# A change to a kernel

A Trainium2 kernel in raw Bass. Each change is traced through the code before it is run; then its result is given, and at the end why.

## The inputs

From the reference program:

~~~python
kernel_name = 'mk_gnn_preln_d1_gnn_r8_65d0c7'
_drawn_inputs = setup_inputs
def setup_inputs(seed: int=0):
    np.random.seed(seed)
    _w = jnp.asarray
    def _rec_inputs():
        import jax
        import jax.numpy as jnp
        _gk = jax.random.key(seed)
        x = -0.0001006 + 1 * jax.random.normal(jax.random.fold_in(_gk, 1), (12500, 96), jnp.float32)
        src = jax.random.randint(jax.random.fold_in(_gk, 2), (200000,), 0, 12500, jnp.int32)
        dst = jnp.minimum((12500 * jax.random.uniform(jax.random.fold_in(_gk, 3), (200000,)) ** 2.0).astype(jnp.int32), 99999)
        _o = jnp.argsort(dst, stable=True)
        src = src[_o]
        dst = dst[_o]
        edge_attr_32 = 0.000196303 + 1.00016 * jax.random.normal(jax.random.fold_in(_gk, 11), (200000, 32), jnp.float32)
        return (x, src, dst, edge_attr_32)
    x, src, dst, edge_attr_32 = _rec_inputs()
    def _L0_gnn_setup():
        import jax, jax.numpy as jnp
        import numpy as np
        N, E = (6250, 100000)
        DIN = DOUT = 96
        DE = 32
        def _egnn_conv(x, src, dst, edge_attr, W_msg, W_edge, W_root, b):
            msg = x[src] @ W_msg + edge_attr @ W_edge
            agg = jax.ops.segment_max(msg, dst, num_segments=x.shape[0])
            agg = jnp.where(jnp.isneginf(agg), 0.0, agg)
            return agg + x @ W_root + b
        key = jax.random.key(seed)
        ks = jax.random.split(key, 10)
        rn = lambda k, sh, sc: jax.random.normal(k, sh, jnp.float32) * sc
        return {'X': rn(ks[0], (N, DIN), 1.0), 'edge_index': jax.random.randint(ks[1], (2, E), 0, N, jnp.int32), 'edge_attr': rn(ks[2], (E, DE), 1.0), 'W1_msg': rn(ks[3], (DIN, DOUT), DIN ** (-0.5)), 'W1_edge': rn(ks[4], (DE, DOUT), DE ** (-0.5)), 'W1_root': rn(ks[5], (DIN, DOUT), DIN ** (-0.5)), 'b1': jnp.zeros((DOUT,), jnp.float32), 'W2_msg': rn(ks[6], (DOUT, DOUT), DOUT ** (-0.5)), 'W2_edge': rn(ks[7], (DE, DOUT), DE ** (-0.5)), 'W2_root': rn(ks[8], (DOUT, DOUT), DOUT ** (-0.5)), 'b2': jnp.zeros((DOUT,), jnp.float32)}
    _L0_gnn_all = _L0_gnn_setup()
    _L0_gnn_in = {k: v for k, v in _L0_gnn_all.items() if k in ('W1_msg', 'W1_edge', 'W1_root', 'b1', 'W2_msg', 'W2_edge', 'W2_root', 'b2')}
    del _L0_gnn_all
    return {'x': x, 'src': src, 'dst': dst, 'edge_attr_32': edge_attr_32, 'L0_gnn_W1_msg': _L0_gnn_in['W1_msg'], 'L0_gnn_W1_edge': _L0_gnn_in['W1_edge'], 'L0_gnn_W1_root': _L0_gnn_in['W1_root'], 'L0_gnn_b1': _L0_gnn_in['b1'], 'L0_gnn_W2_msg': _L0_gnn_in['W2_msg'], 'L0_gnn_W2_edge': _L0_gnn_in['W2_edge'], 'L0_gnn_W2_root': _L0_gnn_in['W2_root'], 'L0_gnn_b2': _L0_gnn_in['b2']}
def setup_inputs(seed=0):
    import zlib
    import numpy as np
    out = dict(_drawn_inputs(seed))
    spreads = {'L0_gnn_b1': (0.0, 0.267), 'L0_gnn_b2': (0.0, 0.376)}
    factors = {}
    for name, (base, spread) in spreads.items():
        noise = np.random.default_rng([zlib.crc32(name.encode()), seed]).standard_normal(out[name].shape)
        drawn = base * np.exp(spread * noise) if base else spread * noise
        out[name] = jnp.asarray(drawn.astype(out[name].dtype))
    for name, factor in factors.items():
        out[name] = (out[name] * factor).astype(out[name].dtype)
    return out
~~~

## The kernel

This version passes the check below.

~~~python
from contextlib import ExitStack
import numpy as np
import concourse.bass as bass
from concourse import mybir
ALU = mybir.AluOpType
ACT = mybir.ActivationFunctionType
AX = mybir.AxisListType
F32 = mybir.dt.float32
BF16 = mybir.dt.bfloat16
I32 = mybir.dt.int32
P = 128
TPB = 4
BLOCK = P * TPB
PAIR = 2 * BLOCK
EPS = 1e-5
SLOPE = 0.01
BIG = 3.3895313892515355e38
def cdiv(a, b):
    return -(-a // b)
def wait(eng, sem, value):
    if isinstance(value, int) and value <= 0:
        return
    eng.wait_ge(sem, value)
def build(nc, x, src_t, dst_t, dst_run, ea_t, weights, out, N, E):
    D = x.shape[1]
    DE = ea_t.shape[1]
    NBLK = x.shape[0] // BLOCK
    NCOL = NBLK * TPB
    EBLK = ea_t.shape[0]
    ECOL = EBLK * TPB
    ITERS = (EBLK - 3) // 4
    LAST_TILES = cdiv(E - (EBLK - 1) * BLOCK, P)
    assert EBLK == 4 * ITERS + 3 and NBLK % 2 == 1 and D == 96 and DE == 32 and NCOL <= P
    NPAIR = cdiv(EBLK, 2)
    GROUP = [(0, 3)] + [(a, min(a + 8, NBLK)) for a in range(3, NBLK, 8)]
    LAST_P = (N - (NBLK - 1) * BLOCK) // TPB
    assert N % TPB == 0
    y_table = nc.dram_tensor("y_table", (NBLK * BLOCK, D), F32, kind="Internal").ap()
    run_table = nc.dram_tensor("run_table", (NPAIR * PAIR, D), F32, kind="Internal").ap()
    mask_table = nc.dram_tensor("mask_table", (EBLK * BLOCK,), BF16, kind="Internal").ap()
    x_v = x.rearrange("(a p t) d -> p a t d", p=P, t=TPB)
    y_v = y_table.rearrange("(a p t) d -> a p (t d)", p=P, t=TPB)
    out_v = out[0:(NBLK - 1) * BLOCK].rearrange("(a p t) d -> a p (t d)", p=P, t=TPB)
    out_last = out[(NBLK - 1) * BLOCK:N].rearrange("(p t) d -> p (t d)", t=TPB)
    run_v = run_table.rearrange("(q p t) d -> q p (t d)", p=P, t=2 * TPB)
    mask_store = mask_table.rearrange("(p c) -> p c", p=P)
    mask_load = mask_table.rearrange("(o e) -> o e", o=1)
    dst_len = EBLK * BLOCK
    dst_prev = dst_run[0:dst_len].rearrange("(p c) -> p c", p=P)
    dst_cur = dst_run[1:dst_len + 1].rearrange("(p c) -> p c", p=P)
    ea_v = ea_t.rearrange("b f e -> (b f) e")
    with ExitStack() as ctx:
        def sb(name, shape, dt):
            return ctx.enter_context(nc.sbuf_tensor(name, shape, dt))
        def banks(name, n):
            return ctx.enter_context(nc.psum_tensor(name, [P, n, BLOCK], F32))
        def sem(name):
            return ctx.enter_context(nc.semaphore(name))
        x_sb = sb("x_sb", [P, NCOL, D], F32)
        root = sb("root", [P, NCOL, D], F32)
        has_edge = sb("has_edge", [P, NCOL], F32)
        end_row = sb("end_row", [P, NCOL], I32)
        ident = sb("ident", [P, P], F32)
        below = sb("below", [P, P], F32)
        ones = sb("ones", [P, P], F32)
        big_row = sb("big_row", [1, D], BF16)
        w_node = [sb(f"w_node{k}", [D + 1, 2 * D], F32) for k in range(2)]
        w_edge = [sb(f"w_edge{k}", [P, D], F32) for k in range(2)]
        dst_p = sb("dst_p", [P, ECOL], BF16)
        dst_c = sb("dst_c", [P, ECOL], BF16)
        dst_a = sb("dst_a", [P, ECOL], I32)
        dst_b = sb("dst_b", [P, ECOL], I32)
        dst_i = sb("dst_i", [P, ECOL], I32)
        mask_sb = sb("mask_sb", [P, ECOL], BF16)
        iota_row = sb("iota_row", [P, P], F32)
        iota_part = sb("iota_part", [P, 1], F32)
        moments = sb("moments", [P, NCOL, 6], F32)
        mean = sb("mean", [P, NCOL], F32)
        diff = sb("diff", [P, NCOL], F32)
        square = sb("square", [P, NCOL], F32)
        std = sb("std", [P, NCOL], F32)
        var = sb("var", [P, NCOL], F32)
        rstd = sb("rstd", [P, NCOL], F32)
        eps = sb("eps", [P, 1], F32)
        feat = [sb(f"feat{s}", [P, TPB, D], F32) for s in range(2)]
        feat_t = [sb(f"feat_t{s}", [D + 1, BLOCK], F32) for s in range(2)]
        y_sb = [sb(f"y_sb{s}", [P, TPB, D], F32) for s in range(2)]
        agg = [sb(f"agg{s}", [P, TPB, D], F32) for s in range(2)]
        work = sb("work", [P, TPB, D], F32)
        idx = [sb(f"idx{p}", [P, 2 * TPB], I32) for p in range(2)]
        ea_sb = sb("ea_sb", [P, BLOCK], F32)
        mask_row = [sb(f"mask_row{p}", [1, PAIR], BF16) for p in range(2)]
        rows = [sb(f"rows{s}", [P, TPB, D], F32) for s in range(4)]
        mask_all = [sb(f"mask_all{b}", [D, BLOCK], BF16) for b in range(2)]
        run = [sb(f"run{b}", [D, BLOCK], F32) for b in range(2)]
        run_rows = [sb(f"run_rows{p}", [P, 2 * TPB, D], F32) for p in range(2)]
        hot_p = [sb(f"hot_p{b}", [P, TPB, P], BF16) for b in range(2)]
        hot_c = [sb(f"hot_c{b}", [P, TPB, NCOL], BF16) for b in range(2)]
        deg = sb("deg", [P, NCOL], F32)
        deg_sum = sb("deg_sum", [P, NBLK], F32)
        through = sb("through", [P, NBLK], F32)
        before = sb("before", [P, NBLK], F32)
        upto = sb("upto", [P, NCOL], F32)
        end_e = sb("end_e", [P, NCOL], I32)
        end_x = sb("end_x", [P, NCOL], I32)
        end_y = sb("end_y", [P, NCOL], I32)
        pair_a, pair_b, pair_c = (banks(n, 2) for n in ("pair_a", "pair_b", "pair_c"))
        ps_count = banks("ps_count", 1)[:, 0, :]
        ps_iota = banks("ps_iota", 1)[:, 0, :]
        ps_msg = ps_turn = [pair_a[:, b, :] for b in range(2)]
        ps_mask = [pair_b[:, b, :] for b in range(2)]
        ps_back = [pair_c[:, b, :] for b in range(2)]
        ps_node = [v[:, :, 0:4 * D].rearrange("p h (t d) -> p h t d", t=2) for v in (pair_b, pair_c)]
        s_x = [sem(f"x_loaded{g}") for g in range(len(GROUP))]
        s_weights = sem("weights_loaded")
        s_dst_runs = sem("dst_runs_loaded")
        s_dst_tiles = sem("dst_tiles_loaded")
        s_iota = sem("iota_made")
        s_const = sem("constants_made")
        s_mask = sem("mask_steps")
        s_mask_stored = sem("mask_stored")
        s_split = sem("dst_split_steps")
        s_moments = sem("moments_made")
        s_stat = sem("statistics_steps")
        s_std = sem("std_made")
        s_rstd = sem("rstd_made")
        s_deg = sem("degree_steps")
        s_deg_sums = sem("degree_sums_made")
        s_fin = sem("output_made")
        s_out = [sem(f"output_stored{s}") for s in range(2)]
        class Nodes:
            def __init__(self, k):
                self.feat_ready = sem(f"feat_ready{k}")
                self.turned = sem(f"turned{k}")
                self.turn_copied = sem(f"turn_copied{k}")
                self.projected = sem(f"projected{k}")
                self.y_copied = sem(f"y_copied{k}")
                self.root_copied = sem(f"root_copied{k}")
                self.y_stored = [sem(f"y_stored{k}_{s}") for s in range(2)]
        class Edges:
            def __init__(self, k):
                self.idx_loaded = [sem(f"idx_loaded{k}_{p}") for p in range(2)]
                self.ea_loaded = [sem(f"ea_loaded{k}_{p}") for p in range(2)]
                self.gathered = [sem(f"gathered{k}_{s}") for s in range(4)]
                self.mask_spread = sem(f"mask_spread{k}")
                self.mask_copied = sem(f"mask_copied{k}")
                self.messages = sem(f"messages{k}")
                self.hot_ready = sem(f"hot_ready{k}")
                self.hot_used = sem(f"hot_used{k}")
                self.scanned = sem(f"scanned{k}")
                self.back = sem(f"back{k}")
                self.back_copied = sem(f"back_copied{k}")
                self.run_stored = [sem(f"run_stored{k}_{p}") for p in range(2)]
                self.end_gathered = [sem(f"end_gathered{k}_{s}") for s in range(2)]
                self.node_steps = sem(f"node_steps{k}")
        POOL_CONSTANTS = 5
        WEIGHT_LOADS = 2 * 7
        STATISTICS_STEPS = 6
        DEGREE_STEPS = 16
        nodes = [Nodes(k) for k in range(2)]
        edges = [Edges(k) for k in range(2)]
        def over_group(eng, step, a0, a1):
            if a0 == 0:
                for a in range(3):
                    step(a, a % 2, a // 2)
                a0 = 3
            if a0 < a1:
                with eng.Fori(a0 // 2, a1 // 2) as i:
                    step(i * 2 + 1, 1, i)
                    step(i * 2 + 2, 0, i + 1)
        def over_nodes(eng, step):
            over_group(eng, step, 0, NBLK)
        def over_edges(eng, step):
            for p in range(2):
                step(0, p, [TPB, TPB])
            with eng.Fori(1, ITERS) as i:
                for p in range(2):
                    step(i, p, [TPB, TPB])
            step(ITERS, 0, [TPB, TPB])
            step(ITERS, 1, [LAST_TILES])
        PAIRS_OF = [cdiv(NPAIR, 2), NPAIR // 2]
        BLOCKS_OF = [cdiv(NBLK, 2), NBLK // 2]
        def columns(v, a):
            return v[:, bass.ds(a * TPB, TPB)]
        block = ctx.enter_context(nc.Block())
        @block.sync
        def _(sp):
            def store_y(k):
                def step(a, s, u):
                    wait(sp, nodes[k].y_copied, a + 1)
                    sp.dma_start(y_v[bass.ds(a, 1)].rearrange("o p f -> (o p) f"),
                                 y_sb[s][:].rearrange("p t d -> p (t d)")).then_inc(nodes[k].y_stored[s], 16)
                return step
            def load_edges(k):
                m = edges[k]
                def step(i, p, tiles):
                    q, n, w = i * 2 + p, i * 4 + 2 * p, len(tiles)
                    for b in range(2):
                        wait(sp, m.gathered[2 * p + b], i * (16 * TPB))
                    sp.dma_start(idx[p][:], src_t[bass.ds(q, 1)].rearrange("o p t -> (o p) t")
                                 ).then_inc(m.idx_loaded[p], 16)
                    wait(sp, m.messages, n - 2)
                    sp.dma_start(ea_sb[2 * p * DE:(2 * p + w) * DE, :],
                                 ea_v[bass.ds(n * DE, w * DE), :]).then_inc(m.ea_loaded[p], 16)
                    sp.dma_start(mask_row[p][:, 0:w * BLOCK],
                                 mask_load[:, bass.ds(n * BLOCK, w * BLOCK)]).then_inc(m.ea_loaded[p], 16)
                return step
            def store_out(a, s, u):
                wait(sp, s_fin, a + 1)
                sp.dma_start(out_v[bass.ds(a, 1)].rearrange("o p f -> (o p) f"),
                             y_sb[s][:].rearrange("p t d -> p (t d)")).then_inc(s_out[s], 16)
            for g, (a0, a1) in enumerate(GROUP):
                sp.dma_start(x_sb[:, TPB * a0:TPB * a1, :].rearrange("p (a t) d -> p a (t d)", t=TPB),
                             x_v[:, a0:a1].rearrange("p a t d -> p a (t d)")).then_inc(s_x[g], 16)
                if g == 1:
                    sp.dma_start(dst_b[:], dst_prev).then_inc(s_dst_runs, 16)
                    sp.dma_start(dst_a[:], dst_cur).then_inc(s_dst_runs, 16)
            sp.dma_start(dst_i[:], dst_t).then_inc(s_dst_tiles, 16)
            over_group(sp, store_y(0), *GROUP[0])
            sp.wait_ge(s_mask, 2)
            sp.dma_start(mask_store, mask_sb[:]).then_inc(s_mask_stored, 16)
            over_group(sp, store_y(0), GROUP[0][1], NBLK)
            sp.wait_ge(s_mask_stored, 16)
            over_edges(sp, load_edges(0))
            over_nodes(sp, store_y(1))
            over_edges(sp, load_edges(1))
            over_group(sp, store_out, 0, NBLK - 2)
            store_out(NBLK - 2, 1, NBLK // 2 - 1)
            sp.wait_ge(s_fin, NBLK)
            sp.dma_start(out_last, y_sb[0][0:LAST_P].rearrange("p t d -> p (t d)")).then_inc(s_out[0], 16)
            for s in range(2):
                sp.wait_ge(s_out[s], 16 * BLOCKS_OF[s])
        @block.gpsimd
        def _(pool):
            def gather(dst, table, index):
                return pool.indirect_dma_start(out=dst, out_offset=None, in_=table,
                                               in_offset=bass.IndirectOffsetOnAxis(ap=index, axis=0))
            def gather_edges(k):
                m = edges[k]
                def step(i, p, tiles):
                    for b, count in enumerate(tiles):
                        s = 2 * p + b
                        if b == 0:
                            wait(pool, m.idx_loaded[p], i * 16 + 16)
                        wait(pool, m.messages, i * 4 + s - 3)
                        pool.nop(nofuse=True)
                        for t in range(count):
                            gather(rows[s][:, t, :], y_table, idx[p][:, t + TPB * b:t + TPB * b + 1]
                                   ).then_inc(m.gathered[s], 16)
                return step
            def gather_ends(k):
                m = edges[k]
                for p in range(2):
                    pool.wait_ge(m.run_stored[p], 16 * PAIRS_OF[p])
                pool.wait_ge(s_deg, DEGREE_STEPS)
                for a in range(NBLK):
                    wait(pool, m.node_steps, (2 + k) * (a - 2) + 1)
                    for t in range(TPB):
                        c = a * TPB + t
                        gather(agg[a % 2][:, t, :], run_table, end_row[:, c:c + 1]).then_inc(m.end_gathered[a % 2], 16)
            pool.iota(iota_row[:], [[1, P]], base=0, channel_multiplier=0,
                      allow_small_or_imprecise_dtypes=True).then_inc(s_iota, 1)
            pool.iota(iota_part[:], [[0, 1]], base=0, channel_multiplier=1,
                      allow_small_or_imprecise_dtypes=True).then_inc(s_iota, 1)
            pool.memset(ones[:], 1.0).then_inc(s_iota, 1)
            pool.memset(big_row[:], BIG).then_inc(s_iota, 1)
            pool.memset(eps[:], EPS).then_inc(s_iota, 1)
            for k in range(2):
                for s in range(2):
                    pool.wait_ge(nodes[k].y_stored[s], 16 * BLOCKS_OF[s])
                over_edges(pool, gather_edges(k))
                gather_ends(k)
        @block.tensor
        def _(pe):
            def project(k):
                m = nodes[k]
                def step(a, s, u):
                    wait(pe, m.feat_ready, a + 1)
                    wait(pe, m.turn_copied, a - 1)
                    for t in range(TPB):
                        mm = pe.transpose(ps_turn[s][0:D, t * P:(t + 1) * P], feat[s][:, t, :], ident[:])
                    mm.then_inc(m.turned, 1)
                    wait(pe, m.turn_copied, a + 1)
                    wait(pe, m.y_copied, a - 1)
                    wait(pe, m.root_copied, a - 1)
                    for t in range(TPB):
                        mm = pe.matmul(ps_node[s][:, t // 2, t % 2, :], feat_t[s][:, t * P:(t + 1) * P],
                                       w_node[k][:], start=True, stop=True)
                    mm.then_inc(m.projected, 1)
                return step
            def form_messages(k):
                m = edges[k]
                def step(i, p, tiles):
                    for b, count in enumerate(tiles):
                        n, w, s = i * 4 + 2 * p + b, count * P, 2 * p + b
                        if b == 0:
                            wait(pe, m.ea_loaded[p], i * 32 + 32)
                        wait(pe, m.mask_copied, n - 1)
                        pe.matmul(ps_mask[b][0:D, 0:w], big_row[:], mask_row[p][:, b * BLOCK:b * BLOCK + w],
                                  start=True, stop=True).then_inc(m.mask_spread, 1)
                        wait(pe, m.scanned, n - 1)
                        wait(pe, m.gathered[s], i * (16 * TPB) + 16 * count)
                        for t in range(count):
                            pe.matmul(ps_msg[b][0:D, t * P:(t + 1) * P], rows[s][:, t, :], ident[:],
                                      is_transpose=True, start=(t == 0), stop=False)
                        pe.matmul(ps_msg[b][0:D, 0:w], w_edge[k][s * DE:(s + 1) * DE, :],
                                  ea_sb[s * DE:(s + 1) * DE, 0:w], start=False, stop=True).then_inc(m.messages, 1)
                    if k == 0:
                        for b, count in enumerate(tiles):
                            n = i * 4 + 2 * p + b
                            wait(pe, m.hot_ready, n + 1)
                            for t in range(count):
                                first = isinstance(n, int) and n == 0 and t == 0
                                last = isinstance(n, int) and n == EBLK - 1 and t == count - 1
                                mm = pe.matmul(ps_count[:, 0:NCOL], hot_p[b][:, t, :], hot_c[b][:, t, :],
                                               start=first, stop=last, skip_group_check=True)
                            mm.then_inc(m.hot_used, 1)
                    for b, count in enumerate(tiles):
                        n = i * 4 + 2 * p + b
                        wait(pe, m.scanned, n + 1)
                        wait(pe, m.back_copied, n - 1)
                        for t in range(count):
                            mm = pe.transpose(ps_back[b][:, t * D:(t + 1) * D], run[b][:, t * P:(t + 1) * P],
                                              ident[0:D, 0:D])
                        mm.then_inc(m.back, 1)
                return step
            pe.wait_ge(s_const, 7)
            pe.wait_ge(s_iota, POOL_CONSTANTS)
            pe.wait_ge(s_weights, 16 * WEIGHT_LOADS)
            for k in range(2):
                over_nodes(pe, project(k))
                pe.wait_ge(nodes[k].y_copied, NBLK)
                pe.wait_ge(nodes[k].root_copied, NBLK)
                over_edges(pe, form_messages(k))
                if k == 0:
                    pe.wait_ge(s_deg, 2)
                    pe.matmul(ps_iota[:, 0:NBLK], below[:], deg_sum[:], start=True, stop=True)
                    pe.matmul(ps_iota[:, P:P + NBLK], ones[:], deg_sum[:], start=True,
                              stop=True).then_inc(s_deg_sums, 1)
        @block.scalar
        def _(act):
            def project(k):
                m = nodes[k]
                def step(a, s, u):
                    wait(act, m.turned, a + 1)
                    wait(act, m.projected, a - 1)
                    act.activation(feat_t[s][0:D, :], ps_turn[s][0:D, :], ACT.Relu if k == 0 else ACT.Copy
                                   ).then_inc(m.turn_copied, 1)
                    wait(act, m.projected, a + 1)
                    wait(act, m.y_stored[s], u * 16)
                    act.activation(y_sb[s][:].rearrange("p (h t) d -> p h t d", h=2), ps_node[s][:, :, :, 0:D],
                                   ACT.Copy).then_inc(m.y_copied, 1)
                    act.activation(columns(root, a).rearrange("p (h t) d -> p h t d", h=2),
                                   ps_node[s][:, :, :, D:2 * D], ACT.Copy).then_inc(m.root_copied, 1)
                return step
            def move_edges(k):
                m = edges[k]
                def step(i, p, tiles):
                    for b, count in enumerate(tiles):
                        n, w = i * 4 + 2 * p + b, count * P
                        wait(act, m.mask_spread, n + 1)
                        wait(act, m.scanned, n - 1)
                        act.activation(mask_all[b][:, 0:w], ps_mask[b][0:D, 0:w], ACT.Copy
                                       ).then_inc(m.mask_copied, 1)
                    wait(act, m.run_stored[p], i * 16)
                    for b, count in enumerate(tiles):
                        n = i * 4 + 2 * p + b
                        wait(act, m.back, n + 1)
                        act.activation(run_rows[p][:, b * TPB:b * TPB + count, :],
                                       ps_back[b][:, 0:count * D].rearrange("p (t d) -> p t d", d=D),
                                       ACT.Copy).then_inc(m.back_copied, 1)
                    wait(act, m.back_copied, i * 4 + 2 * p + len(tiles))
                    act.dma_start(run_v[bass.ds(i * 2 + p, 1)].rearrange("o p f -> (o p) f"),
                                  run_rows[p][:].rearrange("p t d -> p (t d)")).then_inc(m.run_stored[p], 16)
                return step
            for k, (w_msg, w_e, w_root, bias) in enumerate(weights):
                act.dma_start(w_node[k][0:D, 0:D], w_msg).then_inc(s_weights, 16)
                act.dma_start(w_node[k][0:D, D:2 * D], w_root).then_inc(s_weights, 16)
                act.dma_start(w_node[k][D:D + 1, D:2 * D], bias.rearrange("(o d) -> o d", o=1)).then_inc(s_weights, 16)
                for r in range(4):
                    act.dma_start(w_edge[k][r * DE:(r + 1) * DE, :], w_e).then_inc(s_weights, 16)
            def deviation(g):
                a0, a1 = GROUP[g]
                act.wait_ge(s_stat, STATISTICS_STEPS * (g + 1))
                act.activation(std[:, TPB * a0:TPB * a1], var[:, TPB * a0:TPB * a1], ACT.Sqrt,
                               bias=eps[:, 0:1]).then_inc(s_std, 1)
            act.wait_ge(s_iota, POOL_CONSTANTS)
            deviation(0)
            for g, (a0, a1) in enumerate(GROUP):
                if g + 1 < len(GROUP):
                    deviation(g + 1)
                over_group(act, project(0), a0, a1)
            over_edges(act, move_edges(0))
            over_nodes(act, project(1))
            over_edges(act, move_edges(1))
        @block.vector
        def _(dve):
            def chain(sm):
                done = [0]
                def step(ins):
                    done[0] += 1
                    ins.then_inc(sm, 1)
                    dve.wait_ge(sm, done[0])
                return step
            def normalise(a, s, u):
                wait(dve, nodes[0].turned, a - 1)
                for t in range(TPB):
                    c = a * TPB + t
                    ins = dve.tensor_scalar(feat[s][:, t, :], x_sb[:, bass.ds(c, 1), :].rearrange("p o d -> p (o d)"),
                                            mean[:, bass.ds(c, 1)], rstd[:, bass.ds(c, 1)], ALU.subtract, ALU.mult)
                ins.then_inc(nodes[0].feat_ready, 1)
            def scan(k):
                m = edges[k]
                def step(i, p, tiles):
                    for b, count in enumerate(tiles):
                        n, w = i * 4 + 2 * p + b, count * P
                        if k == 0:
                            wait(dve, m.hot_used, n - 1)
                            for hot, of, size in ((hot_p, dst_p, P), (hot_c, dst_c, NCOL)):
                                shape = [P, count, size]
                                ins = dve.tensor_tensor(
                                    hot[b][:, 0:count, :],
                                    ps_iota[:, 0:size].unsqueeze(1).to_broadcast(shape),
                                    of[:, bass.ds(n * TPB, count)].unsqueeze(2).to_broadcast(shape), ALU.is_equal)
                            ins.then_inc(m.hot_ready, 1)
                        wait(dve, m.messages, n + 1)
                        wait(dve, m.mask_copied, n + 1)
                        wait(dve, m.back, n - 1)
                        wait(dve, m.scanned, n)
                        first = isinstance(n, int) and n == 0
                        dve.tensor_tensor_scan(run[b][:, 0:w], mask_all[b][:, 0:w], ps_msg[b][0:D, 0:w],
                                               0.0 if first else run[1 - b][:, BLOCK - 1:BLOCK],
                                               ALU.min, ALU.max).then_inc(m.scanned, 1)
                return step
            def find_ends():
                link = chain(s_deg)
                c_all = ps_count[:, 0:NCOL]
                link(dve.tensor_copy(deg[:], c_all))
                link(dve.tensor_reduce(deg_sum[:], c_all.rearrange("p (a t) -> p a t", t=TPB), AX.X, ALU.add))
                dve.wait_ge(s_deg_sums, 1)
                total = ps_iota[:, P:P + NBLK]
                link(dve.tensor_tensor_scan(through[:], ones[:, 0:NBLK], total, 0.0, ALU.mult, ALU.add))
                link(dve.tensor_tensor(through[:], through[:], total, ALU.subtract))
                link(dve.tensor_tensor(before[:], through[:], ps_iota[:, 0:NBLK], ALU.add))
                deg_v = deg[:].rearrange("p (a t) -> p a t", t=TPB)
                upto_v = upto[:].rearrange("p (a t) -> p a t", t=TPB)
                for t in range(TPB):
                    link(dve.tensor_tensor(upto_v[:, :, t], before[:] if t == 0 else upto_v[:, :, t - 1],
                                           deg_v[:, :, t], ALU.add))
                link(dve.tensor_scalar(end_e[:], upto[:], -1.0, 0.0, ALU.add, ALU.max))
                link(dve.tensor_scalar(has_edge[:], deg[:], 1.0, None, ALU.min))
                link(dve.tensor_scalar(end_x[:], end_e[:], P - 1, 3, ALU.bitwise_and, ALU.logical_shift_left))
                link(dve.tensor_scalar(end_y[:], end_e[:], 7, 7, ALU.logical_shift_right, ALU.bitwise_and))
                link(dve.tensor_scalar(end_e[:], end_e[:], 10, 10, ALU.logical_shift_right, ALU.logical_shift_left))
                link(dve.tensor_tensor(end_x[:], end_x[:], end_y[:], ALU.bitwise_or))
                link(dve.tensor_tensor(end_row[:], end_x[:], end_e[:], ALU.bitwise_or))
            def finish(k):
                m, steps = edges[k], 2 + k
                def step(a, s, u):
                    wait(dve, m.end_gathered[s], u * (16 * TPB) + 16 * TPB)
                    wait(dve, nodes[1].feat_ready if k == 0 else s_fin, a)
                    shape = [P, TPB, D]
                    dve.tensor_tensor(work[:], agg[s][:], columns(has_edge, a).unsqueeze(2).to_broadcast(shape),
                                      ALU.mult).then_inc(m.node_steps, 1)
                    wait(dve, m.node_steps, a * steps + 1)
                    dve.tensor_tensor(work[:], work[:], columns(root, a), ALU.add).then_inc(m.node_steps, 1)
                    wait(dve, m.node_steps, a * steps + 2)
                    if k == 0:
                        wait(dve, nodes[1].turned, a - 1)
                    ins = dve.scalar_tensor_tensor(out=feat[s][:], in0=work[:], scalar=SLOPE, in1=work[:],
                                                   op0=ALU.mult, op1=ALU.max)
                    if k == 0:
                        ins.then_inc(nodes[1].feat_ready, 1)
                    else:
                        ins.then_inc(m.node_steps, 1)
                        wait(dve, m.node_steps, a * steps + 3)
                        wait(dve, s_out[s], u * 16)
                        dve.tensor_tensor(y_sb[s][:], feat[s][:], columns(x_sb, a), ALU.add).then_inc(s_fin, 1)
                return step
            for s in range(2):
                dve.memset(feat_t[s][D:D + 1, :], 1.0).then_inc(s_const, 1)
                dve.memset(w_node[s][D:D + 1, 0:D], 0.0).then_inc(s_const, 1)
            dve.wait_ge(s_iota, POOL_CONSTANTS)
            dve.tensor_scalar(ident[:], iota_row[:], iota_part[:, 0:1], None, ALU.is_equal).then_inc(s_const, 1)
            dve.tensor_scalar(below[:], iota_row[:], iota_part[:, 0:1], None, ALU.is_gt).then_inc(s_const, 1)
            dve.tensor_copy(ps_iota[:, 0:P], iota_row[:]).then_inc(s_const, 1)
            stat_link = chain(s_stat)
            def statistics(g):
                a0, a1 = GROUP[g]
                dve.wait_ge(s_x[g], 16)
                with dve.Fori(a0, a1) as a:
                    for t in range(TPB):
                        ins = dve.bn_stats(moments[:, bass.ds(a * TPB + t, 1), :].rearrange("p o f -> p (o f)"),
                                           x_sb[:, bass.ds(a * TPB + t, 1), :].rearrange("p o d -> p (o d)"))
                    ins.then_inc(s_moments, 1)
                dve.wait_ge(s_moments, a1)
                cols = slice(TPB * a0, TPB * a1)
                mom = moments[:, cols, :]
                mean_e, m2_e, mean_o, m2_o = (mom[:, :, f] for f in (1, 2, 4, 5))
                mn, df, sq, vr = (v[:, cols] for v in (mean, diff, square, var))
                stat_link(dve.tensor_tensor(mn, mean_e, mean_o, ALU.add))
                stat_link(dve.tensor_scalar(mn, mn, 0.5, None, ALU.mult))
                stat_link(dve.tensor_tensor(df, mean_e, mean_o, ALU.subtract))
                stat_link(dve.scalar_tensor_tensor(out=sq, in0=df, scalar=0.25, in1=df, op0=ALU.mult, op1=ALU.mult))
                stat_link(dve.tensor_tensor(vr, m2_e, m2_o, ALU.add))
                stat_link(dve.scalar_tensor_tensor(out=vr, in0=vr, scalar=1.0 / D, in1=sq, op0=ALU.mult, op1=ALU.add))
            statistics(0)
            for g, (a0, a1) in enumerate(GROUP):
                if g + 1 < len(GROUP):
                    statistics(g + 1)
                cols = slice(TPB * a0, TPB * a1)
                dve.wait_ge(s_std, g + 1)
                dve.reciprocal(rstd[:, cols], std[:, cols]).then_inc(s_rstd, 1)
                dve.wait_ge(s_rstd, g + 1)
                over_group(dve, normalise, a0, a1)
                if g == 0:
                    dve.wait_ge(s_dst_runs, 32)
                    dve.tensor_tensor(mask_sb[:], dst_b[:], dst_a[:], ALU.is_equal).then_inc(s_mask, 1)
                    dve.wait_ge(s_mask, 1)
                    dve.tensor_scalar(mask_sb[:], mask_sb[:], 2.0, -1.0, ALU.mult, ALU.add).then_inc(s_mask, 1)
            dve.wait_ge(s_dst_tiles, 16)
            dve.wait_ge(s_mask_stored, 16)
            link = chain(s_split)
            link(dve.tensor_scalar(dst_a[:], dst_i[:], 2, P - 1, ALU.logical_shift_right, ALU.bitwise_and))
            link(dve.tensor_copy(dst_p[:], dst_a[:]))
            link(dve.tensor_scalar(dst_b[:], dst_i[:], 9, 2, ALU.logical_shift_right, ALU.logical_shift_left))
            link(dve.tensor_scalar(dst_a[:], dst_i[:], TPB - 1, None, ALU.bitwise_and))
            link(dve.tensor_tensor(dst_c[:], dst_a[:], dst_b[:], ALU.add))
            over_edges(dve, scan(0))
            dve.wait_ge(edges[0].hot_used, EBLK)
            find_ends()
            over_nodes(dve, finish(0))
            over_edges(dve, scan(1))
            over_nodes(dve, finish(1))
def kernel(**inputs):
    import concourse.bacc as bacc
    from concourse.bass_utils import run_bass_kernel_spmd
    a = {n: np.ascontiguousarray(v) for n, v in inputs.items()}
    x, src, dst, ea = a["x"], a["src"], a["dst"], a["edge_attr_32"]
    N, D = x.shape
    E, DE = ea.shape
    nblk, eblk = cdiv(N, BLOCK), cdiv(E, BLOCK)
    npair = cdiv(eblk, 2)
    x_pad = np.zeros((nblk * BLOCK, D), x.dtype)
    x_pad[:N] = x
    src_pad = np.zeros(npair * PAIR, src.dtype)
    src_pad[:E] = src
    dst_run = np.full(1 + eblk * BLOCK, N, dst.dtype)
    dst_run[0] = -1
    dst_run[1:E + 1] = dst
    ea_pad = np.zeros((eblk * BLOCK, DE), ea.dtype)
    ea_pad[:E] = ea
    arrays = {
        "x_pad": x_pad,
        "src_tiles": np.ascontiguousarray(src_pad.reshape(npair, 2 * TPB, P).transpose(0, 2, 1)),
        "dst_tiles": np.ascontiguousarray(dst_run[1:].reshape(eblk * TPB, P).T),
        "dst_run": dst_run,
        "edge_attr_t": np.ascontiguousarray(ea_pad.reshape(eblk, BLOCK, DE).transpose(0, 2, 1)),
    }
    names = [[f"L0_gnn_{w}" for w in (f"W{k}_msg", f"W{k}_edge", f"W{k}_root", f"b{k}")] for k in (1, 2)]
    arrays |= {n: a[n] for layer in names for n in layer}
    nc = bacc.Bacc("TRN2", target_bir_lowering=False, num_devices=1)
    aps = {n: nc.dram_tensor(n, v.shape, mybir.dt.from_np(v.dtype), kind="ExternalInput").ap()
           for n, v in arrays.items()}
    out = nc.dram_tensor("out", (N, D), F32, kind="ExternalOutput").ap()
    build(nc, aps["x_pad"], aps["src_tiles"], aps["dst_tiles"], aps["dst_run"], aps["edge_attr_t"],
          [[aps[n] for n in layer] for layer in names], out, N, E)
    r = run_bass_kernel_spmd(nc, [{n: v for n, v in arrays.items()}], core_ids=[0])
    return r.results[0]["out"]
~~~

## The check

Each version is built for the chip and then run in the instruction-level simulator with its race detector on. The run must end, and the outputs must be finite and agree with the reference within bounds. A version can fail by a data race, a semaphore race, a deadlock, NaN or inf, wrong values, a read of memory that it has not written, or a refusal by the build. The simulator fills memory that was never written with NaN and refuses most reads of bytes that still belong to an earlier tile.

## Change 1, to the kernel above

~~~diff
--- before.py
+++ after.py
@@ -32,7 +32,8 @@
     LAST_TILES = cdiv(E - (EBLK - 1) * BLOCK, P)
     assert EBLK == 4 * ITERS + 3 and NBLK % 2 == 1 and D == 96 and DE == 32 and NCOL <= P
     NPAIR = cdiv(EBLK, 2)
-    GROUP = [(0, 3)] + [(a, min(a + 8, NBLK)) for a in range(3, NBLK, 8)]
+    GROUP_MAX = 6
+    GROUP = [(0, 3)] + [(a, min(a + GROUP_MAX, NBLK)) for a in range(3, NBLK, GROUP_MAX)]
     LAST_P = (N - (NBLK - 1) * BLOCK) // TPB
     assert N % TPB == 0
     y_table = nc.dram_tensor("y_table", (NBLK * BLOCK, D), F32, kind="Internal").ap()
@@ -74,12 +75,10 @@
         mask_sb = sb("mask_sb", [P, ECOL], BF16)
         iota_row = sb("iota_row", [P, P], F32)
         iota_part = sb("iota_part", [P, 1], F32)
-        moments = sb("moments", [P, NCOL, 6], F32)
         mean = sb("mean", [P, NCOL], F32)
-        diff = sb("diff", [P, NCOL], F32)
-        square = sb("square", [P, NCOL], F32)
+        square = [sb(f"square{j}", [P, TPB * GROUP_MAX, D], F32) for j in range(2)]
+        square_sum = sb("square_sum", [P, NCOL], F32)
         std = sb("std", [P, NCOL], F32)
-        var = sb("var", [P, NCOL], F32)
         rstd = sb("rstd", [P, NCOL], F32)
         eps = sb("eps", [P, 1], F32)
         feat = [sb(f"feat{s}", [P, TPB, D], F32) for s in range(2)]
@@ -112,7 +111,7 @@
         ps_back = [pair_c[:, b, :] for b in range(2)]
         ps_node = [v[:, :, 0:4 * D].rearrange("p h (t d) -> p h t d", t=2) for v in (pair_b, pair_c)]
         s_x = [sem(f"x_loaded{g}") for g in range(len(GROUP))]
-        s_weights = sem("weights_loaded")
+        s_weights = [sem(f"weights_loaded{k}") for k in range(2)]
         s_dst_runs = sem("dst_runs_loaded")
         s_dst_tiles = sem("dst_tiles_loaded")
         s_iota = sem("iota_made")
@@ -120,8 +119,11 @@
         s_mask = sem("mask_steps")
         s_mask_stored = sem("mask_stored")
         s_split = sem("dst_split_steps")
-        s_moments = sem("moments_made")
-        s_stat = sem("statistics_steps")
+        s_sum = sem("sums_made")
+        s_mean = sem("means_made")
+        s_centered = sem("centered")
+        s_squared = sem("squared")
+        s_square_sum = sem("square_sums_made")
         s_std = sem("std_made")
         s_rstd = sem("rstd_made")
         s_deg = sem("degree_steps")
@@ -154,8 +156,7 @@
                 self.end_gathered = [sem(f"end_gathered{k}_{s}") for s in range(2)]
                 self.node_steps = sem(f"node_steps{k}")
         POOL_CONSTANTS = 5
-        WEIGHT_LOADS = 2 * 7
-        STATISTICS_STEPS = 6
+        WEIGHT_LOADS = 7
         DEGREE_STEPS = 16
         nodes = [Nodes(k) for k in range(2)]
         edges = [Edges(k) for k in range(2)]
@@ -182,6 +183,8 @@
         BLOCKS_OF = [cdiv(NBLK, 2), NBLK // 2]
         def columns(v, a):
             return v[:, bass.ds(a * TPB, TPB)]
+        def columns_of(g):
+            return slice(TPB * GROUP[g][0], TPB * GROUP[g][1])
         block = ctx.enter_context(nc.Block())
         @block.sync
         def _(sp):
@@ -272,22 +275,30 @@
                 gather_ends(k)
         @block.tensor
         def _(pe):
-            def project(k):
+            def turn(k, a, s):
                 m = nodes[k]
+                wait(pe, m.feat_ready, a + 1)
+                wait(pe, m.turn_copied, a - 1)
+                for t in range(TPB):
+                    mm = pe.transpose(ps_turn[s][0:D, t * P:(t + 1) * P], feat[s][:, t, :], ident[:])
+                mm.then_inc(m.turned, 1)
+            def project(k, a, s):
+                m = nodes[k]
+                wait(pe, m.turn_copied, a + 1)
+                wait(pe, m.y_copied, a - 1)
+                wait(pe, m.root_copied, a - 1)
+                for t in range(TPB):
+                    mm = pe.matmul(ps_node[s][:, t // 2, t % 2, :], feat_t[s][:, t * P:(t + 1) * P],
+                                   w_node[k][:], start=True, stop=True)
+                mm.then_inc(m.projected, 1)
+            def turn_and_project(k):
                 def step(a, s, u):
-                    wait(pe, m.feat_ready, a + 1)
-                    wait(pe, m.turn_copied, a - 1)
-                    for t in range(TPB):
-                        mm = pe.transpose(ps_turn[s][0:D, t * P:(t + 1) * P], feat[s][:, t, :], ident[:])
-                    mm.then_inc(m.turned, 1)
-                    wait(pe, m.turn_copied, a + 1)
-                    wait(pe, m.y_copied, a - 1)
-                    wait(pe, m.root_copied, a - 1)
-                    for t in range(TPB):
-                        mm = pe.matmul(ps_node[s][:, t // 2, t % 2, :], feat_t[s][:, t * P:(t + 1) * P],
-                                       w_node[k][:], start=True, stop=True)
-                    mm.then_inc(m.projected, 1)
-                return step
+                    turn(k, a + 1, 1 - s)
+                    project(k, a, s)
+                turn(k, 0, 0)
+                over_group(pe, step, 0, NBLK - 2)
+                step(NBLK - 2, 1, None)
+                project(k, NBLK - 1, 0)
             def form_messages(k):
                 m = edges[k]
                 def step(i, p, tiles):
@@ -326,9 +337,9 @@
                 return step
             pe.wait_ge(s_const, 7)
             pe.wait_ge(s_iota, POOL_CONSTANTS)
-            pe.wait_ge(s_weights, 16 * WEIGHT_LOADS)
             for k in range(2):
-                over_nodes(pe, project(k))
+                pe.wait_ge(s_weights[k], 16 * WEIGHT_LOADS)
+                turn_and_project(k)
                 pe.wait_ge(nodes[k].y_copied, NBLK)
                 pe.wait_ge(nodes[k].root_copied, NBLK)
                 over_edges(pe, form_messages(k))
@@ -339,20 +350,32 @@
                               stop=True).then_inc(s_deg_sums, 1)
         @block.scalar
         def _(act):
-            def project(k):
+            def copy_turned(k, a, s):
                 m = nodes[k]
+                wait(act, m.turned, a + 1)
+                wait(act, m.projected, a - 1)
+                act.activation(feat_t[s][0:D, :], ps_turn[s][0:D, :], ACT.Relu if k == 0 else ACT.Copy
+                               ).then_inc(m.turn_copied, 1)
+            def copy_projected(k, a, s, u):
+                m = nodes[k]
+                wait(act, m.projected, a + 1)
+                wait(act, m.y_stored[s], u * 16)
+                act.activation(y_sb[s][:].rearrange("p (h t) d -> p h t d", h=2), ps_node[s][:, :, :, 0:D],
+                               ACT.Copy).then_inc(m.y_copied, 1)
+                act.activation(columns(root, a).rearrange("p (h t) d -> p h t d", h=2),
+                               ps_node[s][:, :, :, D:2 * D], ACT.Copy).then_inc(m.root_copied, 1)
+            def copy_nodes(k, between=None):
                 def step(a, s, u):
-                    wait(act, m.turned, a + 1)
-                    wait(act, m.projected, a - 1)
-                    act.activation(feat_t[s][0:D, :], ps_turn[s][0:D, :], ACT.Relu if k == 0 else ACT.Copy
-                                   ).then_inc(m.turn_copied, 1)
-                    wait(act, m.projected, a + 1)
-                    wait(act, m.y_stored[s], u * 16)
-                    act.activation(y_sb[s][:].rearrange("p (h t) d -> p h t d", h=2), ps_node[s][:, :, :, 0:D],
-                                   ACT.Copy).then_inc(m.y_copied, 1)
-                    act.activation(columns(root, a).rearrange("p (h t) d -> p h t d", h=2),
-                                   ps_node[s][:, :, :, D:2 * D], ACT.Copy).then_inc(m.root_copied, 1)
-                return step
+                    copy_turned(k, a + 1, 1 - s)
+                    copy_projected(k, a, s, u)
+                cuts = [a0 for a0, _ in GROUP[1:]] if between else []
+                copy_turned(k, 0, 0)
+                for a0, a1 in zip([0] + cuts, cuts + [NBLK - 2]):
+                    if between:
+                        between(a0)
+                    over_group(act, step, a0, a1)
+                step(NBLK - 2, 1, (NBLK - 2) // 2)
+                copy_projected(k, NBLK - 1, 0, (NBLK - 1) // 2)
             def move_edges(k):
                 m = edges[k]
                 def step(i, p, tiles):
@@ -374,24 +397,33 @@
                                   run_rows[p][:].rearrange("p t d -> p (t d)")).then_inc(m.run_stored[p], 16)
                 return step
             for k, (w_msg, w_e, w_root, bias) in enumerate(weights):
-                act.dma_start(w_node[k][0:D, 0:D], w_msg).then_inc(s_weights, 16)
-                act.dma_start(w_node[k][0:D, D:2 * D], w_root).then_inc(s_weights, 16)
-                act.dma_start(w_node[k][D:D + 1, D:2 * D], bias.rearrange("(o d) -> o d", o=1)).then_inc(s_weights, 16)
+                act.dma_start(w_node[k][0:D, 0:D], w_msg).then_inc(s_weights[k], 16)
+                act.dma_start(w_node[k][0:D, D:2 * D], w_root).then_inc(s_weights[k], 16)
+                act.dma_start(w_node[k][D:D + 1, D:2 * D], bias.rearrange("(o d) -> o d", o=1)).then_inc(s_weights[k], 16)
                 for r in range(4):
-                    act.dma_start(w_edge[k][r * DE:(r + 1) * DE, :], w_e).then_inc(s_weights, 16)
+                    act.dma_start(w_edge[k][r * DE:(r + 1) * DE, :], w_e).then_inc(s_weights[k], 16)
+            def squares(g):
+                cols = columns_of(g)
+                act.wait_ge(s_centered, g + 1)
+                wait(act, s_square_sum, g - 1)
+                act.activation(square[g % 2][:, 0:cols.stop - cols.start, :], root[:, cols, :], ACT.Square
+                               ).then_inc(s_squared, 1)
             def deviation(g):
-                a0, a1 = GROUP[g]
-                act.wait_ge(s_stat, STATISTICS_STEPS * (g + 1))
-                act.activation(std[:, TPB * a0:TPB * a1], var[:, TPB * a0:TPB * a1], ACT.Sqrt,
-                               bias=eps[:, 0:1]).then_inc(s_std, 1)
+                cols = columns_of(g)
+                act.wait_ge(s_square_sum, g + 1)
+                act.activation(std[:, cols], square_sum[:, cols], ACT.Sqrt, bias=eps[:, 0:1], scale=1.0 / D
+                               ).then_inc(s_std, 1)
+            def norm_ahead(a0):
+                g = [b[0] for b in GROUP].index(a0) + 1
+                if g < len(GROUP):
+                    squares(g)
+                    deviation(g)
             act.wait_ge(s_iota, POOL_CONSTANTS)
+            squares(0)
             deviation(0)
-            for g, (a0, a1) in enumerate(GROUP):
-                if g + 1 < len(GROUP):
-                    deviation(g + 1)
-                over_group(act, project(0), a0, a1)
+            copy_nodes(0, norm_ahead)
             over_edges(act, move_edges(0))
-            over_nodes(act, project(1))
+            copy_nodes(1)
             over_edges(act, move_edges(1))
         @block.vector
         def _(dve):
@@ -404,11 +436,9 @@
                 return step
             def normalise(a, s, u):
                 wait(dve, nodes[0].turned, a - 1)
-                for t in range(TPB):
-                    c = a * TPB + t
-                    ins = dve.tensor_scalar(feat[s][:, t, :], x_sb[:, bass.ds(c, 1), :].rearrange("p o d -> p (o d)"),
-                                            mean[:, bass.ds(c, 1)], rstd[:, bass.ds(c, 1)], ALU.subtract, ALU.mult)
-                ins.then_inc(nodes[0].feat_ready, 1)
+                dve.tensor_tensor(feat[s][:], columns(root, a),
+                                  columns(rstd, a).unsqueeze(2).to_broadcast([P, TPB, D]), ALU.mult
+                                  ).then_inc(nodes[0].feat_ready, 1)
             def scan(k):
                 m = edges[k]
                 def step(i, p, tiles):
@@ -484,31 +514,28 @@
             dve.tensor_scalar(ident[:], iota_row[:], iota_part[:, 0:1], None, ALU.is_equal).then_inc(s_const, 1)
             dve.tensor_scalar(below[:], iota_row[:], iota_part[:, 0:1], None, ALU.is_gt).then_inc(s_const, 1)
             dve.tensor_copy(ps_iota[:, 0:P], iota_row[:]).then_inc(s_const, 1)
-            stat_link = chain(s_stat)
-            def statistics(g):
-                a0, a1 = GROUP[g]
+            def center(g):
+                cols = columns_of(g)
                 dve.wait_ge(s_x[g], 16)
-                with dve.Fori(a0, a1) as a:
-                    for t in range(TPB):
-                        ins = dve.bn_stats(moments[:, bass.ds(a * TPB + t, 1), :].rearrange("p o f -> p (o f)"),
-                                           x_sb[:, bass.ds(a * TPB + t, 1), :].rearrange("p o d -> p (o d)"))
-                    ins.then_inc(s_moments, 1)
-                dve.wait_ge(s_moments, a1)
-                cols = slice(TPB * a0, TPB * a1)
-                mom = moments[:, cols, :]
-                mean_e, m2_e, mean_o, m2_o = (mom[:, :, f] for f in (1, 2, 4, 5))
-                mn, df, sq, vr = (v[:, cols] for v in (mean, diff, square, var))
-                stat_link(dve.tensor_tensor(mn, mean_e, mean_o, ALU.add))
-                stat_link(dve.tensor_scalar(mn, mn, 0.5, None, ALU.mult))
-                stat_link(dve.tensor_tensor(df, mean_e, mean_o, ALU.subtract))
-                stat_link(dve.scalar_tensor_tensor(out=sq, in0=df, scalar=0.25, in1=df, op0=ALU.mult, op1=ALU.mult))
-                stat_link(dve.tensor_tensor(vr, m2_e, m2_o, ALU.add))
-                stat_link(dve.scalar_tensor_tensor(out=vr, in0=vr, scalar=1.0 / D, in1=sq, op0=ALU.mult, op1=ALU.add))
-            statistics(0)
+                dve.tensor_reduce(mean[:, cols], x_sb[:, cols, :], AX.X, ALU.add).then_inc(s_sum, 1)
+                dve.wait_ge(s_sum, g + 1)
+                dve.tensor_scalar(mean[:, cols], mean[:, cols], 1.0 / D, None, ALU.mult).then_inc(s_mean, 1)
+                dve.wait_ge(s_mean, g + 1)
+                shape = [P, cols.stop - cols.start, D]
+                dve.tensor_tensor(root[:, cols, :], x_sb[:, cols, :], mean[:, cols].unsqueeze(2).to_broadcast(shape),
+                                  ALU.subtract).then_inc(s_centered, 1)
+            def add_squares(g):
+                cols = columns_of(g)
+                dve.wait_ge(s_squared, g + 1)
+                dve.tensor_reduce(square_sum[:, cols], square[g % 2][:, 0:cols.stop - cols.start, :], AX.X, ALU.add
+                                  ).then_inc(s_square_sum, 1)
+            center(0)
             for g, (a0, a1) in enumerate(GROUP):
+                cols = columns_of(g)
                 if g + 1 < len(GROUP):
-                    statistics(g + 1)
-                cols = slice(TPB * a0, TPB * a1)
+                    center(g + 1)
+                if g == 0:
+                    add_squares(0)
                 dve.wait_ge(s_std, g + 1)
                 dve.reciprocal(rstd[:, cols], std[:, cols]).then_inc(s_rstd, 1)
                 dve.wait_ge(s_rstd, g + 1)
@@ -518,6 +545,8 @@
                     dve.tensor_tensor(mask_sb[:], dst_b[:], dst_a[:], ALU.is_equal).then_inc(s_mask, 1)
                     dve.wait_ge(s_mask, 1)
                     dve.tensor_scalar(mask_sb[:], mask_sb[:], 2.0, -1.0, ALU.mult, ALU.add).then_inc(s_mask, 1)
+                if g + 1 < len(GROUP):
+                    add_squares(g + 1)
             dve.wait_ge(s_dst_tiles, 16)
             dve.wait_ge(s_mask_stored, 16)
             link = chain(s_split)
~~~

### Trace

**Step 1. The hunks, in order.**
- `GROUP_MAX = 6` changes `GROUP`, and so the length of `s_x`.
- `moments`, `diff`, `var` and the old `square` go. `square[0..1]` of `[P, 24, 96]` F32 and `square_sum` of `[P, NCOL]` come.
- `s_weights` becomes two semaphores. `s_moments` and `s_stat` go. `s_sum`, `s_mean`, `s_centered`, `s_squared` and `s_square_sum` come.
- `WEIGHT_LOADS` becomes 7, and `columns_of(g)` is added.
- PE: `turn` and `project` are split, and `turn(a + 1)` runs before `project(a)`. The banks are `ps_turn` and `ps_node`.
- ACT: `copy_turned` and `copy_projected` are split in the same way. `squares` and `deviation` are called through `norm_ahead`.
- DVE: `normalise` reads `root` and `rstd`. `center` and `add_squares` replace `statistics`.

**Step 2. Constants and groups.** N = 12500 gives NBLK = 25 and NCOL = 100. E = 200000 gives EBLK = 391, and 4 * 97 + 3 = 391. `range(3, 25, 6)` gives 3, 9, 15, 21, so `GROUP` is (0,3), (3,9), (9,15), (15,21), (21,25). For (3,9), `Fori(1, 4)` covers 3..8. For (21,25), `Fori(10, 12)` covers 21..24. The largest group has 24 columns, which is the size of `square[j]`. Every block is covered once.

**Step 3. Space.** The new pair costs 2 * 24 * 96 * 4 = 18432 bytes per partition. The large entries are `x_sb` and `root` (76800), the dst arrays with the mask (about 28 KB), and rows, runs, feats, masks and the other block buffers (about 43 KB). The total is near 172 KiB, well under the roughly 208 KiB usable. This is not a problem.

**Step 4. Weights.** Each `k` issues 3 + 4 = 7 DMAs of 16 onto its own semaphore, and PE waits for `s_weights[k]` at 112, the full count. Edge weights of the same `k` are used later than that wait. Closed.

**Step 5. Operands and values of the new statistics.** `center` reduces `x_sb` over X into `mean`, scales by 1/96 after `s_sum`, waits on `s_mean`, and writes `root = x - mean`. ACT squares it from SBUF to SBUF. `add_squares` reduces that, and the deviation is `Sqrt(square_sum / D + eps)`, with `eps` guarded by `s_iota`. `normalise` multiplies `root` by the broadcast `rstd`. The formula is the population variance. All operands are SBUF F32, and the reads follow their writers: `s_centered` closes `root`, `s_squared` closes `square`, `s_square_sum` closes `square_sum`.

**Step 6. Is `root` clobbered before it is read?** `copy_projected(a)` overwrites `root` block a after `projected >= a + 1`. That comes after `turn(a)`, which waited for `feat_ready >= a + 1`, incremented by the instruction that read `root` block a. ACT's own `squares` read of the block is earlier and is carried through `s_squared`, `s_square_sum`, `s_std` and `feat_ready`. Ordered.

**Step 7. Slots in the skewed PE and ACT loops.** `turn(a)` waits for `turn_copied >= a - 1`, meaning `copy_turned(a - 2)` has emptied the same bank. `copy_turned(a)` waits for `projected >= a - 1`, meaning `project(a - 2)` has read `feat_t[s]`. `project(a)` waits for both copies of block a - 2. At the end, `over_group(pe, step, 0, 23)` covers 0..22, `step(23, 1, None)` turns 24 and projects 23, then 24 is projected. ACT ends the same way, with u = 11 and 12. These are sound.

**Step 8. Does the norm pipeline across ACT and DVE start?** ACT runs `squares(0)`, then `deviation(0)`, which needs `s_square_sum >= 1`. DVE runs `center(0)`, `center(1)`, `add_squares(0)`, so it arrives. DVE then normalises 0, 1, 2; block 2 needs `turned >= 1`, given by `turn(0)`. Meanwhile ACT runs `copy_turned(0)`, then `norm_ahead(0)` with g = 1. `squares(1)` has `s_centered = 2`, and `deviation(1)` needs `s_square_sum >= 2`. DVE does the mask and `add_squares(1)` after block 2. The mask's loads wait on nothing. This first trip runs.

**Step 9. The second trip.** After `s_std = 2`, DVE at g = 1 does `center(2)`, the reciprocal, and starts `over_group(dve, normalise, 3, 9)`. Only after that loop does it reach `add_squares(g + 1)`, that is `add_squares(2)`.

ACT runs steps 0, 1, 2. These call `copy_turned(1)`, `(2)`, `(3)` and `copy_projected(0)`, `(1)`, `(2)`. With block 0 this leaves `turn_copied` = 4 and `y_copied` = `root_copied` = 3.

Then comes `between(3)`. The index of 3 is 1, so g = 2. `squares(2)` finds `s_centered >= 3` and `s_square_sum >= 1` and completes. `deviation(2)` executes `act.wait_ge(s_square_sum, 3)`. The counter is 2 until `add_squares(2)`.

**Step 10. Can DVE finish blocks 3..8 while ACT stands there?** `normalise(a)` waits for `turned >= a - 1`. PE can go on with `turn_copied` held at 4:
- PE step 3: `turn(4)` needs `feat_ready >= 5` and `turn_copied >= 3`, which is met, giving `turned` = 5. `project(3)` needs `turn_copied >= 4` and copies >= 2, also met.
- PE step 4: `turn(5)` needs `feat_ready >= 6` and `turn_copied >= 4`, met, giving `turned` = 6. `project(4)` needs `turn_copied >= 5`, which is not met.

PE stops with `turned` = 6. On DVE, block 6 needs 5, block 7 needs 6, and both pass. Block 8 needs `turned >= 7`, and that never comes.

**Step 11. The cycle, checked from each side.** ACT waits in `deviation(2)` for DVE's `add_squares(2)`. DVE waits in `normalise(8)` for `turn(6)` on PE. PE waits in `project(4)` for `copy_turned(4)`, which ACT issues in its step 3, behind `deviation(2)`. Is there another incrementer? `s_square_sum` is raised only in `add_squares`, `turned` only in `turn`, and `turn_copied` only in `copy_turned`. Each stream executes its waits in program order, so no timing avoids the cycle. Group 0 escaped because its last block, 2, needed only `turned >= 1`.

**Step 12. Remaining places.** SP has stored y blocks 0..2, and the mask store needs nothing from blocks past 2. SP and Pool then also wait for work that never comes. Steps 5 to 7 show no earlier race or unwritten read on the way to block 8.

**Step 13. Forecast.** The fault is met on every schedule, in the first layer's node phase, before any edge work. The Fori loops hide it from a plain listing, but the simulator should stop with ACT, DVE and PE waiting on each other. The expected failure is a deadlock.

Verdict before the run: it deadlocks (chance of passing: 3 in 100).

### Result

The version deadlocked.

~~~text
DeadlockException: Deadlock detected!
simulate(): machine quiescent with 6 timeline(s) still parked — deadlock:
  Core 0: ACT waits for DVE, DVE waits for PE, PE waits for ACT.
  The program has branches, so an instruction said to be still to come may never run.
  Core 0: ACT is stuck at I-2029 (Activation, kernel.py:414): square_sums_made (Sem118) is 2 and must be >= 3. DVE I-2607 (TensorReduce, kernel.py:530) would add 1, but comes 5 instructions after I-3298, where DVE is stuck; 2 more instructions would add to it.
  Core 0: DVE is stuck at I-3298 (FusedRegOps, just before kernel.py:439): turned0 (Sem127) is 6 and must be >= 7. PE I-1389 (Matmult, kernel.py:283) adds 1 on each pass of its loop, and PE is stuck in that loop at I-1409; 2 more instructions would add to it.
  Core 0: PE is stuck at I-1409 (EventSemaphore, just before kernel.py:291): turn_copied0 (Sem128) is 4 and must be >= 5. ACT I-2043 (Activation, kernel.py:357) would add 1, but comes 5 instructions after I-2029, where ACT is stuck; 8 more instructions would add to it.
  Core 0: PL is stuck at I-331 (EventSemaphore, just before kernel.py:239): y_stored0_0 (Sem132) is 32 and must be >= 208. SP I-92 (DMACopy, kernel.py:194) would add 16, but comes 4 instructions after I-3238, where SP is stuck.
  Core 0: SP is stuck at I-3238 (FusedRegOps, just before kernel.py:194): y_copied0 (Sem130) is 3 and must be >= 4. ACT I-2050 (Activation, kernel.py:363) would add 1, but comes 8 instructions after I-2029, where ACT is stuck; 9 more instructions would add to it.
~~~

## Trying a fix

Steps 9 to 11 found it: `square_sums_made` 2 of 3 holds ACT, `turned0` 6 of 7 DVE, `turn_copied0` 4 of 5 PE. `add_squares(g + 1)` must run after `normalise(a0)`, which ACT needs to reach `squares`, but before the group's tail; splitting the DVE loop leaves ACT unchanged.

~~~diff
--- before.py
+++ after.py
@@ -540,5 +540,6 @@
                 dve.reciprocal(rstd[:, cols], std[:, cols]).then_inc(s_rstd, 1)
                 dve.wait_ge(s_rstd, g + 1)
-                over_group(dve, normalise, a0, a1)
+                mid = a1 if g == 0 else a0 + 2
+                over_group(dve, normalise, a0, mid)
                 if g == 0:
                     dve.wait_ge(s_dst_runs, 32)
@@ -548,4 +549,5 @@
                 if g + 1 < len(GROUP):
                     add_squares(g + 1)
+                over_group(dve, normalise, mid, a1)
             dve.wait_ge(s_dst_tiles, 16)
             dve.wait_ge(s_mask_stored, 16)
~~~

Blocks `a0` and `a0 + 1` need only `turned >= a0`. They let ACT finish step `a0 - 1` and run `squares(g + 1)`, so `add_squares(g + 1)` can answer `deviation(g + 1)`. All later groups take the same split, and group 0 keeps its order. Every block is still covered once: 2 plus 4, or 2 plus 2. Space and semaphores are unchanged. The remaining risk is a fault in the skewed loops or in layer 1 that the deadlock hid. Chance of passing: 88 in 100.

The patched version passed the check.

The pass confirms that the wait cycle is gone and shows no second fault in the check; it was not run on a chip. The patch cures the fault and keeps the change. It gives up an overlap: in groups 1 to 3, DVE now waits at `add_squares(g + 1)` for ACT's `squares(g + 1)` before it may normalise from `a0 + 2` on. Calling `deviation(g + 1)` later on ACT, before step `a1 - 2`, is another place to mend (not run).

## Why change 1 failed

The rule comes from the code: each stream meets its waits in program order, so an increment must not stand behind a wait that depends on work which the stream it would release does only after its own wait. Before the change all statistics up to the variance were DVE work, and `statistics(g + 1)` stood before group g's `normalise`. The Trainium skill's page "Debugging Trainium Hangs" names unsatisfiable semaphore waits as a cause of hangs, so a chip would hang too (not run).

The trace in hindsight. Steps 9 to 11 decided it, by following `deviation(2)`, `normalise(8)` and `project(4)` to one cycle. Their counts hold.

One phrase is false, in step 9: "After `s_std = 2`, DVE at g = 1 does `center(2)`". `center(g + 1)` stands before `dve.wait_ge(s_std, g + 1)`, so `center(2)` does not wait for `s_std` 2. The cycle is unaffected.

The space total in step 3 recounts to about 172 KiB. The first result settles step 12: SP and Pool were parked as well, and no race was reported before the stop. The pass of the patched version agrees with steps 5 to 7, which found the slots and the new statistics sound. No step rested on left-out lines.

To carry over. When a change splits a precomputation between two engines and keeps it one group ahead, check that the partner's increment is issued before those blocks of its loop for the current group that need work which the waiting engine does only after its wait. Compare that loop's last block with how far the third engine can run while the waiting engine stands still.
